# A change to a kernel

A Trainium2 kernel in raw Bass. Each change is traced through the code before it is run; then its result is given, and at the end why.

## The inputs

From the reference program:

~~~python
kernel_name = 'mk_hybrid_d1_jaxref_r4_8e6346'
~~~

The reference program's inputs, by name, type and shape:

~~~text
L0_attn_a_x: float32 [16, 512, 256]
L0_attn_a_time_maa_x: float32 [1, 1, 256]
L0_attn_a_time_maa_w: float32 [1, 1, 256]
L0_attn_a_time_maa_k: float32 [1, 1, 256]
L0_attn_a_time_maa_v: float32 [1, 1, 256]
L0_attn_a_time_maa_r: float32 [1, 1, 256]
L0_attn_a_maa_w1: float32 [256, 128]
L0_attn_a_maa_w2: float32 [4, 32, 256]
L0_attn_a_decay_w1: float32 [256, 64]
L0_attn_a_decay_w2: float32 [64, 256]
L0_attn_a_time_decay: float32 [1, 1, 256]
L0_attn_a_time_faaaa: float32 [1, 16, 1, 1, 16]
L0_attn_a_Wr: float32 [256, 256]
L0_attn_a_Wk: float32 [256, 256]
L0_attn_a_Wv: float32 [256, 256]
L0_attn_a_Wo: float32 [256, 256]
L0_attn_a_ln_g: float32 [256]
L0_attn_a_ln_b: float32 [256]
L0_attn_b_Wq: float32 [256, 256]
L0_attn_b_Wk: float32 [256, 256]
L0_attn_b_Wv: float32 [256, 256]
L0_attn_b_Wb: float32 [256, 8]
L0_attn_b_ln_w: float32 [256]
L0_attn_b_ln_b: float32 [256]
L0_ffn_router_weight: float32 [16, 256]
L0_ffn_e_bias: float32 [16]
L0_ffn_gate_w: float32 [16, 128, 256]
L0_ffn_up_w: float32 [16, 128, 256]
L0_ffn_down_w: float32 [16, 256, 128]
L0_ffn_sh_gate_w: float32 [256, 256]
L0_ffn_sh_up_w: float32 [256, 256]
L0_ffn_sh_down_w: float32 [256, 256]
~~~

## The kernel

This version passes the check below. Parts that the changes do not touch are left out, as marked.

~~~python
import concourse.bass as bass
from concourse import mybir
from contextlib import ExitStack
B, T, C = 16, 512, 256
P = 128
NT = T // P
NH = C // P
E, EH = 16, 128
NS = 2
NE = NS + E
RH, RN, RQ = 16, 16, 64
DH, DN, DQ = 8, 32, 32
EPS = 1e-5
BIG = 1e9
FULL = 2.0 ** 15
XS = FULL / C ** 0.5
ROUTE = 2.5
# ... lines 18 to 26 stand in the diff
        if e > 0:
            yield from (("d", e - 1, 0), ("d", e - 1, 1))
    yield from (("d", NE - 1, 0), ("d", NE - 1, 1))
def merged(stages, counts):
# ... lines 31 to 49 left out
            2, 4, 2, 0, 4, 0, 4, 2,
            2, 4, 2, 0, 4, 0, 4, 2, 4, 0, 0]
def stages_b():
# ... lines 53 to 68 stand in the diff
    for step in order:
        for named in stages:
            if step[0] in named:
                named[step[0]](*step[1:])
def hybrid_layers(nc, x, maa, maa_w1, maa_w2, decay_w1, decay_w2, time_decay, u_col, w_rkvo, ln_a,
# ... lines 74 to 79 left out
    with ctx:
        copies = [0]
        def sb(name, shape, dt=f32, stack=ctx):
            if stack is not ctx:
                name = f"{name}_{copies[0]}"
            return stack.enter_context(nc.sbuf_tensor(name, shape, dt))
        f16 = mybir.dt.float16
        WG, WU = (sb(n, [P, 2, NH, NE * EH], f16) for n in ("WG", "WU"))
        WD = sb("WD", [EH, 2, NE, C], f16)
# ... lines 89 to 100 left out
        WKV, WQB = sb("WKV", [P, NH, 2 * C]), sb("WQB", [P, NH, C + DH])
        LNB = sb("LNB", [P, 2, C])
        K32 = {k: sb("c_" + k, [P, n]) for k, n in CONST32.items() if k != "lane_eye"}
        K16 = {k: sb("c_" + k, [P, n], bf16) for k, n in CONST16.items()}
        XR, X1, X2, X3 = (sb(n, [P, NT, C]) for n in ("XR", "X1", "X2", "X3"))
# ... lines 106 to 112 stand in the diff
        MAT = sb("MAT", [P, DQ, DQ])
        DW2, TD = (MAT[0:64, 8 * k:8 * k + 8, :].rearrange("p a b -> p (a b)") for k in range(2))
        a_dram = nc.dram_tensor("a_scratch", (P, DQ, DQ), f32).ap()
        t_dram = nc.dram_tensor("t_scratch", (P, DQ, DQ), f32).ap()
        ident, identb = K32["ident"], K16["identb"]
        banks = [ctx.enter_context(nc.psum_tensor(f"bank{i}", [P, 512], f32)) for i in range(8)]
# ... lines 119 to 121 left out
        def sem(name):
            sems[name] = ctx.enter_context(nc.semaphore(name))
            return sems[name]
        loaded = sem("loaded")
        n_var, n_rstd = sem("norm_var"), sem("norm_rstd")
        d_chain, p_chain, a_chain = sem("dve_chain"), sem("pool_chain"), sem("act_chain")
# ... lines 128 to 135 stand in the diff
            "ffn_gate", "ffn_up", "ffn_spread", "ffn_tanh", "ffn_gate_read", "ffn_hidden", "ffn_down"))
        f_res, f_out = sem("ffn_result"), sem("ffn_stored")
        filled = sem("ring_filled")
        emptied = [sem(f"ring{i}_emptied") for i in range(3)]
        x_in = sem("x_loaded")
        r_xt, r_xx = sem("r_xt"), sem("r_xx")
        f_eq = sem("ffn_equals")
        r_mixin, r_m, r_half, r_mixed, r_proj = (sem(n) for n in ("r_mix_in", "r_tanh", "r_half_mixed", "r_mixed", "r_projected"))
        r_dt, r_we, r_dec, r_ws = (sem(n) for n in ("r_decay_tanh", "r_rate", "r_decays", "r_chunk_decay"))
        r_k, r_v, r_r, r_kt, r_prod, r_rx = (sem(n) for n in ("r_k", "r_v", "r_rT", "r_kT", "r_product", "r_spread"))
        r_wm, r_e, r_p, r_kw, r_s, r_kv = (sem(n) for n in ("r_rate_masked", "r_weights", "r_scores", "r_kw", "r_state", "r_kv"))
        r_yn, r_yt, r_used = (sem(n) for n in ("r_y_norm", "r_yT", "r_scores_used"))
        r_yv, r_yr = sem("r_y_var"), sem("r_y_rstd")
        r_wx = sem("r_rate_by_channel")
        d_xt, d_vb, d_kb, d_vbb = (sem(n) for n in ("d_xt", "d_values_silu", "d_keys_by_beta", "d_values_by_beta"))
        d_ov, d_or, d_kc = sem("d_out_var"), sem("d_out_rstd"), sem("d_k_copied")
        d_zero, d_kx = sem("d_spread_cleared"), sem("d_keys_spread")
        d_qk, d_sq, d_ss, d_rn, d_kh, d_pt, d_turn, d_exp, d_a, d_st = (sem(n) for n in (
# ... lines 154 to 161 stand in the diff
        def end_block():
            copies[0] += 1
            nc.sync.sem_clear(every_sem)
# ... lines 165 to 167 left out
            def link(ins):
                count[0] += 1
                ins.then_inc(chain, 1)
                eng.wait_ge(chain, count[0])
            return link
        with nc.Block() as block:
            staged = ExitStack()
            G32, U32 = (sb(n, [P, NH, NE * EH], f32, staged) for n in ("g32", "u32"))
            SQ = WD[:, :, :, :].rearrange("p s e n -> p (s e n)").bitcast(f32).rearrange("p (a n) -> p a n", a=NH)
            D32 = sb("d32", [EH, NE, C], f32, staged)
            ONE = sb("one", [P, 1], f32, staged)
# ... lines 179 to 184 left out
            def _(sp):
                sp.dma_start(G32[:, :, :], gate.rearrange("(a p) n -> p a n", p=P)).then_inc(w_in[0], 16)
# ... lines 187 to 205 left out
                at = 0
                for k, cols in CONST32.items():
                    dst = INV[:, :, :].rearrange("p a b -> p (a b)") if k == "lane_eye" else K32[k][:, :]
                    sp.dma_start(dst, c32[:, at:at + cols]).then_inc(loaded, 16)
                    at += cols
                    n += 16
                at = 0
                for k, cols in CONST16.items():
                    sp.dma_start(K16[k][:, :], c16[:, at:at + cols]).then_inc(loaded, 16)
# ... lines 215 to 221 left out
                sp.sem_inc(x_in, 1)
                for weights in w_in:
                    sp.wait_ge(weights, 16)
            @block.tensor
# ... lines 226 to 236 stand in the diff
                pe.transpose(banks[1][0:2 * NE, 0:P], NM[:, :], ident[:, :]).then_inc(w_norm, 1)
                pe.wait_ge(w_max, 1)
                pe.matmul(banks[2][:, 0:2 * NE], MB[:, :], ident[0:2 * NE, 0:2 * NE], start=True, stop=True)\
                  .then_inc(w_norm, 1)
                pe.wait_ge(w_turn, 2)
                pe.transpose(banks[3][0:1, 0:P], DM[:, :], ident[:, :]).then_inc(w_norm, 1)
                pe.wait_ge(w_max, 2)
                pe.matmul(banks[4][:, 0:1], DXB[:, :], ident[0:1, 0:1], start=True, stop=True).then_inc(w_norm, 1)
            @block.scalar
            def _(act):
                act.wait_ge(w_in[0], 16)
                act.activation(SQ[:, :, :], G32[:, :, :], ACT.Square).then_inc(w_sq, 1)
                act.wait_ge(w_in[1], 16)
# ... lines 250 to 259 stand in the diff
                act.copy(WD[:, 0, :, :], D32[:, :, :]).then_inc(w_hi, 1)
            @block.gpsimd
            def _(pool):
# ... lines 263 to 269 stand in the diff
                pool.wait_ge(p_chain, 2)
                pool.wait_ge(x_in, 1)
                pool.wait_ge(w_root, 1)
                for m in range(2):
                    last = pool.tensor_tensor(RN_[:, m * NE:m * NE + NE], N2[:, m * NE:m * NE + NE],
                                              K32["nhalf"][:, 0:NE], ALU.pow)
                last.then_inc(p_chain, 1)
                for n, (w16, w32) in enumerate(((WG[:, :, :, :], G32[:, :, :]), (WU[:, :, :, :], U32[:, :, :]))):
                    pool.wait_ge(w_hi, n + 1)
                    pool.tensor_tensor(w16[:, 1], w32, w16[:, 0], ALU.subtract).then_inc(w_lo, 1)
                    if n == 0:
                        pool.wait_ge(w_root, 2)
                        pool.tensor_tensor(DR[:, :], DB[:, :], K32["nhalf"][:, 0:1], ALU.pow).then_inc(p_chain, 1)
# ... lines 283 to 288 stand in the diff
                link(dve.tensor_reduce(DWM[64:65, :], TD[0:1, :].rearrange("p (h n) -> p h n", n=RN), AX.X, ALU.add))
                dve.tensor_scalar(DWM[0:64, :], DWM[0:64, :], 1.0 / RN, None, ALU.mult)
                dve.tensor_scalar(DWM[64:65, :], DWM[64:65, :], 1.0 / RN, None, ALU.mult)
                for a in range(NH):
                    dve.tensor_scalar(UB[:, a, :], K32["same16"][:, :], UC[:, a:a + 1], None, ALU.mult)
                dve.wait_ge(w_norm, 2)
                dve.tensor_scalar(N2[:, :], banks[0][:, 0:2 * NE], TINY, None, ALU.max).then_inc(w_root, 1)
                dve.wait_ge(w_root, 1)
                dve.wait_ge(p_chain, 3)
                dve.tensor_tensor(NM[:, :], N2[:, :], RN_[:, :], ALU.mult).then_inc(w_turn, 1)
                dve.wait_ge(w_turn, 1)
                link(dve.tensor_tensor(NN[:, 0:NE], NM[:, 0:NE], NM[:, NE:], ALU.mult))
                link(dve.tensor_tensor(RR[:, 0:NE], RN_[:, 0:NE], RN_[:, NE:], ALU.mult))
                dve.wait_ge(w_norm, 3)
                link(dve.tensor_reduce(MX[:, :], banks[1][0:2 * NE, 0:P], AX.X, ALU.max))
                dve.tensor_copy(MB[:, :], MX[:, :].to_broadcast([2 * NE, P])).then_inc(w_max, 1)
                dve.wait_ge(w_norm, 4)
                link(dve.tensor_scalar(MS[:, :], banks[2][:, 0:2 * NE], 1.0 / FULL, None, ALU.mult))
                link(dve.reciprocal(RS[:, :], MS[:, :]))
                g4, u4 = (w[:, :, :].rearrange("p a (e n) -> p a e n", n=EH) for w in (G32, U32))
                def scale(w4, m):
                    for a in range(NH):
# ... lines 311 to 321 stand in the diff
                dve.tensor_scalar(FH[:, :], FH[:, :], 0.5 * HS / (XS * XS), None, ALU.mult)
# ... lines 323 to 328 stand in the diff
                dve.tensor_copy(DXB[:, :], DX[0:1, :].to_broadcast([1, P])).then_inc(w_max, 1)
                dve.wait_ge(w_norm, 6)
# ... lines 331 to 337 stand in the diff
                dve.wait_ge(w_hi, 3)
                dve.tensor_tensor(WD[:, 1, :, :], D32[:, :, :], WD[:, 0, :, :], ALU.subtract).then_inc(w_lo, 1)
# ... lines 340 to 343 left out
        def measure(dve, link, src, tiles):
# ... lines 345 to 351 left out
            dve.tensor_scalar(ve[:, a:b, 0], mv[:, a:b, 1], EPS, None, ALU.add).then_inc(n_var, 1)
        def standardise(dve, link, src, dst, tiles, turn):
            a, b = tiles
            dve.wait_ge(n_rstd, turn)
# ... lines 356 to 362 left out
        def root(pool, tiles, turn):
            a, b = tiles
            pool.wait_ge(n_var, turn)
            pool.tensor_tensor(ve[:, a:b, 1], ve[:, a:b, 0], K32["nhalf"][:, 0:b - a], ALU.pow).then_inc(n_rstd, 1)
            pool.wait_ge(n_rstd, turn)
        class Ffn:
            def __init__(self, tag, src, dst, stack, spare=None, lo_on_pool=True):
                self.lo_on_pool = lo_on_pool
                def t(n, shape, dt=f32):
                    return sb(f"{tag}_{n}", shape, dt, stack)
# ... lines 373 to 376 left out
                self.lt = t("lt", [E, T])
                self.sc, self.scb, self.gs, self.rk, self.wt, self.cw = (
# ... lines 379 to 385 stand in the diff
                for a, bank in enumerate((YA, YB)):
                    for t in range(NT):
                        last = pe.transpose(bank[:, t * P:t * P + P], NF[:, t, a * P:a * P + P], ident[:, :])
# ... lines 389 to 455 left out
            def act_gate(self, act, e, a):
# ... lines 457 to 461 left out
                act.activation(self.th[:, :], GB[:, :], ACT.Tanh, scale=FG[:, e:e + 1]).then_inc(f_tanh, 1)
            def act_hi(self, act, e):
# ... lines 464 to 466 left out
                act.copy(self.hp[:, e % 2, 0, :], self.h[:, :]).then_inc(f_hi, 1)
# ... lines 468 to 471 left out
            def lo(self, eng, e):
# ... lines 473 to 485 left out
            def dve_ranks(self, dve, link, values, n, low, ranks_out):
                v = values.rearrange("p (t e) -> p t e", e=n)
                mine = v.unsqueeze(3).to_broadcast([P, NT, n, n])
                other = v.unsqueeze(2).to_broadcast([P, NT, n, n])
                gt, eq = self.gt[:, :, 0:n, 0:n], self.eq[:, :, 0:n, 0:n]
                dve.tensor_tensor(gt, other, mine, ALU.is_gt)
                link(dve.tensor_tensor(eq, other, mine, ALU.is_equal))
                lo = low.rearrange("p (a b) -> p a b", b=n).unsqueeze(1).to_broadcast([P, NT, n, n])
                link(dve.tensor_tensor(eq, eq, lo, ALU.mult))
                link(dve.tensor_tensor(gt, gt, eq, ALU.add))
                link(dve.tensor_reduce(ranks_out.rearrange("p (t e) -> p t e", e=n), gt, AX.X, ALU.add))
            def dve_rank_groups(self, dve, link):
# ... lines 498 to 500 left out
                sc4 = self.sc[:, :].rearrange("p (t e) -> p t e", e=E)
                link(dve.tensor_tensor(self.scb[:, :].rearrange("p (t e) -> p t e", e=E), sc4,
                                       EB[:, :].unsqueeze(1).to_broadcast([P, NT, E]), ALU.add))
                g4 = self.scb[:, :].rearrange("p (g e) -> p g e", e=4)
                dve.tensor_tensor(self.pair[:, :, 0:3], g4[:, :, 0:3], g4[:, :, 1:4], ALU.add)
# ... lines 506 to 517 stand in the diff
                link(dve.tensor_reduce(self.sum[:, 0:NT], cw4, AX.X, ALU.add))
                link(dve.tensor_scalar(self.sum[:, 0:NT], self.sum[:, 0:NT], 1e-20, None, ALU.add))
                link(dve.reciprocal(self.sum[:, NT:], self.sum[:, 0:NT]))
                link(dve.tensor_tensor(cw4, cw4, self.sum[:, NT:].unsqueeze(2).to_broadcast([P, NT, E]), ALU.mult))
# ... lines 522 to 526 left out
                dve.tensor_copy(C3[:, :, 2 * E:3 * E], cw4).then_inc(f_c3, 1)
# ... lines 528 to 549 left out
            def dve_out(self, dve):
                dve.wait_ge(f_dn, NE)
                for n, bank in enumerate((YA, YB)):
                    dve.scalar_tensor_tensor(self.dst[:, 2 * n:2 * n + 2, :], bank[:, :].rearrange("p (t c) -> p t c", c=C),
                                             FO[:, :], self.src[:, 2 * n:2 * n + 2, :], ALU.mult, ALU.add).then_inc(f_res, 1)
# ... lines 555 to 560 left out
        def rwkv_ffn(rwkv_to=X1, ffn_rows=(X3, X3), norm_row=True, stores=()):
# ... lines 562 to 566 left out
            with ExitStack() as stack:
                def t(n, shape, dt=f32):
                    return sb("a_" + n, shape, dt, stack)
                if rwkv:
# ... lines 571 to 579 left out
                    RX = t("rx", [P, NH, 8, P])
# ... lines 581 to 586 left out
                if ffn_on:
                    spare = [RX[:, a, :, :].rearrange("p h n -> p (h n)") for a in range(NH)] if rwkv else None
# ... lines 589 to 597 left out
                TURN = turns([name for step in ORDER_A for name in fills(step)])
                def bank(name):
                    return RING[TURN[name] % 3]
                def take(pe, name):
                    n = TURN[name]
                    if n >= 3:
                        pe.wait_ge(emptied[n % 3], n // 3)
                    return RING[n % 3]
                def wait_fill(eng, name):
                    eng.wait_ge(filled, TURN[name] + 1)
                    return bank(name)
                def empty(name):
                    return emptied[TURN[name] % 3]
                with nc.Block() as block:
# ... lines 612 to 620 left out
                    def _(pe):
# ... lines 622 to 669 left out
                        def decays():
# ... lines 671 to 675 left out
                            for i in range(NT):
                                for a in range(NH):
                                    rates = WX[:, i * C + a * P:i * C + a * P + P]
                                    at = 128 + a * 8 + 2 * i
# ... lines 680 to 695 left out
                        def scores(i):
                            pe.wait_ge(r_kt, 2)
                            pe.wait_ge(r_rx, 2 * i + 2)
                            for a in range(NH):
                                b = take(pe, ("score", i, a))
                                for c in range(2):
                                    at = i * P + c * RQ
# ... lines 703 to 705 left out
                        def carried(i, c):
                            b, at = bank(("y", i)), i * P + c * RQ
# ... lines 708 to 712 left out
                        def intra(i):
# ... lines 714 to 716 left out
                            for c in range(2):
                                rows = slice(c * RQ, c * RQ + RQ)
# ... lines 719 to 753 left out
                        stages = dict(mix_in=mix_in, mix_first=mix_first, mix=mix, use=use, decay_rates=decay_rates,
# ... lines 755 to 758 left out
                    def _(act):
# ... lines 760 to 821 left out
                        stages = dict(mix_in=mix_in, mix_first=mix_first, use=use, decay_rates=decay_rates, decays=decays,
# ... lines 823 to 825 left out
                    def _(dve):
# ... lines 827 to 909 left out
                        stages = dict(mix_in=mix_in, mix=mix, decay_rates=decay_rates, scores=scores,
# ... lines 911 to 914 left out
                    def _(pool):
# ... lines 916 to 923 left out
                        def spread(i):
# ... lines 925 to 932 left out
                        def decayed(i):
# ... lines 934 to 938 left out
                            for c in range(2):
                                rows = slice(c * RQ, c * RQ + RQ)
# ... lines 941 to 965 left out
                            pool.tensor_tensor(yve[:, i, 1:2], yve[:, i, 0:1], K32["nhalf"][:, 0:1], ALU.pow)\
# ... lines 967 to 972 left out
                        stages = dict(decays=decays, prep=prep, scores=scores, inter=inter, turn_y=turn_y,
# ... lines 974 to 977 left out
        def delta_ffn(delta_to=X3, ffn_rows=(X1, X2), load_row=None, store_row=None):
# ... lines 979 to 981 left out
            with ExitStack() as stack:
                def t(n, shape, dt=f32):
                    return sb("b_" + n, shape, dt, stack)
# ... lines 985 to 991 stand in the diff
                    TMP = QX[:, :, :, :].rearrange("p a h n -> p (a h n)").rearrange("p (c j) -> p c j", j=DQ)
                    AS = t("as", [P, 2, C])
                    PT = t("pT", [P, NT, DH, DQ])
                    TI = t("ti", [P, NT, DH, DQ])
                    S = t("s", [P, NH, P])
                    O = ND
                spare = [v.rearrange("p a b -> p (a b)") for v in
                         (MAT[:, :, :], TI[:, :, :, :].rearrange("p t h j -> p (t h) j"))] if delta else None
                ffn = Ffn("fb", *ffn_rows, stack, spare)
# ... lines 1001 to 1007 stand in the diff
                    n = TURN[name]
                    if n >= 3:
                        pe.wait_ge(emptied[n % 3], n // 3)
                    return RING[n % 3]
                def wait_fill(eng, name):
                    eng.wait_ge(filled, TURN[name] + 1)
                    return RING[TURN[name] % 3]
                def empty(name):
                    return emptied[TURN[name] % 3]
                def uses(k):
                    return len([n for n in TURN.values() if n % 3 == k])
                with nc.Block() as block:
                    @block.sync
                    def _(sp):
# ... lines 1022 to 1044 left out
                        for c in range(4):
                            for i in range(NT):
                                sp.dma_start(TI[32 * c:32 * c + 32, i, :, :], t_v[c][:, i, :, :]).then_inc(d_tld, 16)
                        sp.wait_ge(d_tld, 16 * 16)
                    @block.tensor
                    def _(pe):
                        def project_in():
                            for a in range(NH):
# ... lines 1053 to 1055 left out
                                last.then_inc(filled, 1)
                        def project(i):
# ... lines 1058 to 1061 left out
                            last.then_inc(filled, 1)
# ... lines 1063 to 1066 left out
                            last.then_inc(filled, 1)
                        def turn(i):
                            pe.wait_ge(d_kh, i + 1)
                            b = take(pe, ("t1", i))
                            for a in range(NH):
                                pe.transpose(b[:, a * P:a * P + P], Q[:, i, a * P:a * P + P], ident[:, :])
                                last = pe.transpose(b[:, C + a * P:C + a * P + P], KH[:, i, a * P:a * P + P], ident[:, :])
                            last.then_inc(filled, 1)
# ... lines 1075 to 1081 stand in the diff
                            pe.wait_ge(d_kx, 4 * i + 4)
                            pe.wait_ge(d_exp, i + 1)
                            b = take(pe, ("ap", i))
                            for c in range(4):
                                rows, toks = slice(32 * c, 32 * c + 32), slice(i * P + 32 * c, i * P + 32 * c + 32)
                                for a in range(NH):
                                    pe.matmul(b[rows, a * P:a * P + P], KBT[:, a, toks], KX[:, a, :, rows], start=True, stop=True)
                                    last = pe.matmul(b[rows, C + a * P:C + a * P + P], KHT[:, a, toks], QX[:, a, :, rows],
                                                     start=True, stop=True)
                            last.then_inc(filled, 1)
                        def key_state(g):
                            rows, toks = slice(32 * (g % 4), 32 * (g % 4) + 32), slice(g * 32, g * 32 + 32)
# ... lines 1094 to 1115 stand in the diff
                                pe.wait_ge(d_os, i)
                            for a in range(NH):
                                pe.matmul(outputs(g)[:, a * P:a * P + P], QT[:, a, g * 32:g * 32 + 32], S[:, a, :],
                                          start=a == 0, stop=False)
                        def values(g):
# ... lines 1121 to 1124 left out
                            if c == 3:
                                last.then_inc(d_o, 1)
                        def update(g):
                            i, c = g // 4, g % 4
                            pe.wait_ge(d_vs, g + 1)
                            if g < 15:
                                for a in range(NH):
                                    last = pe.matmul(SP[:, a * P:a * P + P], KH[:, i, a * P:a * P + P],
                                                     VP[:, c, a * P:a * P + P], start=g == 0 and a == 0,
                                                     stop=True, skip_group_check=True)
# ... lines 1135 to 1142 stand in the diff
                        link = linker(act, a_chain)
                        def project_in():
                            for a in range(NH):
                                b = wait_fill(act, f"x{a}")
                                act.copy(XT[:, a, :], b[:, :]).then_inc(d_xt, 1)
                                act.wait_ge(d_xt, a + 1)
                                act.sem_inc(empty(f"x{a}"), 1)
                        def project(i):
# ... lines 1151 to 1153 left out
                            act.activation(SQ[:, :], b[:, 0:C], ACT.Square).then_inc(d_sq, 1)
                            if i >= 2:
                                act.wait_ge(d_vbb, i - 1)
                            act.copy(KH[:, i, :], b[:, 0:C]).then_inc(d_kc, 1)
# ... lines 1158 to 1160 left out
                            act.copy(Q[:, i, :], b[:, 0:C]).then_inc(d_qk, 1)
                            act.wait_ge(d_qk, i + 1)
                            act.sem_inc(empty(("qb", i)), 1)
                        def turn(i):
                            b = wait_fill(act, ("t1", i))
                            toks = slice(i * P, i * P + P)
                            act.copy(QT[:, :, toks], b[:, 0:C].rearrange("p (a n) -> p a n", a=NH)).then_inc(d_turn, 1)
                            act.copy(KHT[:, :, toks], b[:, C:2 * C].rearrange("p (a n) -> p a n", a=NH)).then_inc(d_turn, 1)
                            if i == 0:
                                act.wait_ge(d_zero, 1)
                            else:
                                act.wait_ge(filled, TURN["ap", i - 1] + 1)
                            for h in range(4):
                                rows = slice(DN * h, DN * h + DN)
# ... lines 1175 to 1178 left out
                            act.sem_inc(empty(("t1", i)), 1)
                            b = wait_fill(act, ("t2", i))
                            act.copy(KBT[:, :, toks], b[:, 0:C].rearrange("p (a n) -> p a n", a=NH)).then_inc(d_turn, 1)
                            act.wait_ge(d_turn, 3 * i + 3)
                            act.sem_inc(empty(("t2", i)), 1)
                        def pairs(i):
                            b = wait_fill(act, ("ap", i))
# ... lines 1186 to 1201 stand in the diff
                    def _(dve):
                        link = linker(dve, d_chain)
                        def project(i):
# ... lines 1205 to 1211 left out
                            dve.tensor_tensor(VB[:, i, :], b[:, C:2 * C], SG[:, i % 2, 0:C], ALU.mult).then_inc(d_vb, 1)
                            dve.wait_ge(d_vb, i + 1)
                            dve.sem_inc(empty(("kv", i)), 1)
                            dve.wait_ge(d_kc, i + 1)
                            dve.wait_ge(d_rn, i + 1)
                            kh = KH[:, i, :].rearrange("p (h n) -> p h n", n=DN)
                            dve.tensor_tensor(kh, kh, SS[:, i, 1, :].unsqueeze(2).to_broadcast([P, DH, DN]), ALU.mult)\
                               .then_inc(d_kh, 1)
                        def pairs(i):
# ... lines 1221 to 1226 left out
                            dve.sem_inc(empty(("ap", i)), 1)
                        def invert(r):
                            if r == 1:
                                link(dve.memset(S[:, :, :], 0.0))
                                dve.sem_inc(d_s, 1)
# ... lines 1232 to 1236 left out
                                                         MAT[:, r, a:r].unsqueeze(1).to_broadcast([P, b - a, r - a]), ALU.mult)
                            link(last)
                            for a, b in parts:
# ... lines 1240 to 1252 stand in the diff
                                dve.tensor_tensor(S[:, :, :], SP[:, 0:C].rearrange("p (a n) -> p a n", a=NH),
                                                  K32["same32"][:, :].unsqueeze(1).to_broadcast([P, NH, P]), ALU.mult)\
                                   .then_inc(d_s, 1)
                        def finish(i, part):
                            o = O[:, i, :]
                            if part == 0:
                                dve.wait_ge(d_os, i + 1)
                                link(dve.bn_stats(ostats[:, i, :], o))
                                link(dve.bn_aggr(omv[:, i, :], ostats[:, i, :]))
                                dve.tensor_scalar(ove[:, i, 0:1], omv[:, i, 1:2], EPS, None, ALU.add).then_inc(d_ov, 1)
# ... lines 1263 to 1272 left out
                                measure(dve, link, delta_to, (i, i + 1))
                            else:
                                standardise(dve, link, delta_to, NF, (i, i + 1), x3_turn(i))
# ... lines 1276 to 1282 stand in the diff
                    @block.gpsimd
                    def _(pool):
                        def project(i):
                            pool.wait_ge(d_ss, i + 1)
# ... lines 1287 to 1295 stand in the diff
                            vb = VB[:, i, :].rearrange("p (h n) -> p h n", n=DN)
                            pool.tensor_tensor(vb, vb, beta, ALU.mult).then_inc(d_vbb, 1)
                        def turn(i):
                            pool.wait_ge(d_turn, 3 * i + 1)
                            if i >= 1:
                                pool.wait_ge(filled, TURN["ap", i - 1] + 1)
                            toks = slice(i * P, i * P + P)
# ... lines 1303 to 1310 left out
                                pool.tensor_tensor(ove[:, i, 1:2], ove[:, i, 0:1], K32["nhalf"][:, 0:1], ALU.pow)\
# ... lines 1312 to 1316 left out
                        stages = dict(project=project, turn=turn, finish=finish)
# ... lines 1318 to 1364 left out
def constants():
# ... lines 1366 to 1368 left out
    same = chunk[:, None] == chunk[None, :]
    eye = np.eye(P)
    mats = {
# ... lines 1372 to 1374 left out
        "earlier": q[:, None] < np.arange(RQ)[None, :],
        "chunks": -(chunk[:, None] == np.arange(2)[None, :]).astype(np.float32),
        "heads8": p[:, None] // RN == np.arange(8)[None, :],
        "same16": p[:, None] // RN == p[None, :] // RN,
# ... lines 1379 to 1386 stand in the diff
    c32 = np.concatenate([np.asarray(mats[k], np.float32) for k in CONST32], 1)
# ... lines 1388 to 1394 stand in the diff
    import concourse.bacc as bacc
    from concourse.bass_utils import run_bass_kernel_spmd as run
    i = {k[3:]: np.asarray(v) for k, v in inputs.items()}
    def halves(v):
# ... lines 1399 to 1402 left out
    c32, c16 = constants()
# ... lines 1404 to 1430 left out
~~~

## The check

Each version is built for the chip and then run in the instruction-level simulator with its race detector on. The run must end, and the outputs must be finite and agree with the reference within bounds. A version can fail by a data race, a semaphore race, a deadlock, NaN or inf, wrong values, a read of memory that it has not written, or a refusal by the build. The simulator fills memory that was never written with NaN and refuses most reads of bytes that still belong to an earlier tile.

## Change 1, to the kernel above

~~~diff
--- before.py
+++ after.py
@@ -18,9 +18,8 @@
 HS = FULL / (C * ROUTE)
 TINY = 1e-30
 CONST32 = {"ident": 128, "before": 128, "after": 128, "earlier": RQ, "chunks": 2, "heads8": 8,
-           "same16": 128, "same32": 128, "heads4": 4, "causal": DQ, "group_low": 16,
-           "expert_low": 256, "nhalf": 32, "lane_eye": DQ * DQ}
-CONST16 = {"identb": 128, "forbid": 512, "pick": E * P}
+           "same16": 128, "same32": 128, "heads4": 4, "causal": DQ, "nhalf": 32, "lane_eye": DQ * DQ}
+CONST16 = {"identb": 128, "forbid": 512, "pick": E * P, "group_low": 16, "expert_low": 256}
 def experts_in_order():
     for e in range(NE):
         yield from (("g", e, 0), ("g", e, 1), ("u", e, 0), ("u", e, 1))
@@ -53,16 +52,16 @@
     s = [("project_in",), ("ffn_turn",), ("project", 0), ("route",), ("project", 1), ("turn", 0), ("rank_groups",),
          ("project", 2), ("pairs", 0), ("turn", 1), ("project", 3), ("pairs", 1), ("turn", 2), ("rank_experts",),
          ("pairs", 2), ("turn", 3), ("pairs", 3), ("weigh",), ("parts",)]
-    s += [("invert", r) for r in range(1, DQ)] + [("norm_x",)]
+    s += [("invert", r) for r in range(1, DQ)] + [("norm_x",), ("apply", 0), ("apply", 1)]
     for g in range(T // DQ + 5):
         if g < T // DQ:
-            s += [("key_state", g), ("solve", g), ("update", g)]
+            s += [("key_state", g), ("query", g), ("update", g)]
         if g >= 8 and g % 4 == 0:
             s += [("finish", g // 4 - 2, 4)]
         if 4 <= g < 20:
             s += [("finish", g // 4 - 1, g % 4)]
     return s
-COUNTS_B = [0, 0, 0, 0, 2, 0, 2, 0, 2, 0, 2, 0, 0, 1, 0, 4, 0, 0, 3] + [1] * 11 + [2] * 20 + [10]
+COUNTS_B = [0, 0, 0, 0, 2, 0, 2, 0, 2, 0, 2, 0, 0, 1, 0, 4, 0, 0, 3] + [1] * 11 + [2] * 20 + [10, 0, 0]
 COUNTS_B += [n for g in range(21) for n in [1, 0, g % 3 == 1] * (g < 16) + [0] * (g >= 8 and g % 4 == 0) + [0] * (4 <= g < 20)]
 ORDER_A, ORDER_B = merged(stages_a(), COUNTS_A), merged(stages_b(), COUNTS_B)
 def follow(order, *stages):
@@ -106,7 +105,6 @@
         NR, NF, ND = (sb(n, [P, NT, C]) for n in ("NR", "NF", "ND"))
         stats, mv, ve = sb("stats", [P, NT, 6]), sb("mv", [P, NT, 2]), sb("ve", [P, NT, 2])
         KWP = sb("KWP", [P, 2, C])
-        RP = sb("RP", [P, 4, C])
         VP = sb("VP", [P, 4, C])
         INV = sb("INV", [P, DQ, DQ])
         C3 = sb("C3", [P, NT, P], bf16)
@@ -128,8 +126,8 @@
         f_tr, f_xt, f_xh, f_xl = (sem(n) for n in ("ffn_transposed", "ffn_xt", "ffn_xt_hi", "ffn_xt_lo"))
         f_hi, f_lo = sem("ffn_hidden_hi"), sem("ffn_hidden_lo")
         w_in = [sem(n) for n in ("gate_loaded", "up_loaded", "down_loaded")]
-        w_sq, w_norm, w_root, w_turn, w_max, w_all, w_scaled, w_hi, w_lo, w_dsq = (sem("w_" + n) for n in (
-            "squares", "norms", "roots", "turned", "maxima", "spread", "scaled", "hi", "lo", "down_squares"))
+        w_sq, w_norm, w_root, w_turn, w_max, w_all, w_scaled, w_hi, w_lo, w_dsq, w_half = (sem("w_" + n) for n in (
+            "squares", "norms", "roots", "turned", "maxima", "spread", "scaled", "hi", "lo", "down_squares", "halves"))
         f_lg, f_th, f_lt, f_c3, f_ct, f_cs = (sem(n) for n in (
             "ffn_logits", "ffn_logit_tanh", "ffn_logit_turned", "ffn_parts", "ffn_parts_turned", "ffn_parts_ready"))
         f_g, f_u, f_c, f_tanh, f_gd, f_h, f_dn = (sem(n) for n in (
@@ -154,8 +152,8 @@
             "d_evacuated", "d_squares", "d_sums", "d_rnorm", "d_keys", "d_causal", "d_turned", "d_spread", "d_pairs", "d_pairs_stored_even"))
         d_stores = [d_st, sem("d_pairs_stored_odd")]
         d_mat, d_inv, d_tst, d_tld = (sem(n) for n in ("d_problems", "d_inverse", "d_inverse_stored", "d_inverse_loaded"))
-        d_ks, d_r, d_v, d_vs, d_up, d_s, d_o, d_os = (sem(n) for n in (
-            "d_key_state", "d_rhs", "d_solved", "d_values", "d_updated", "d_state", "d_out", "d_out_read"))
+        d_wk, d_ks, d_vs, d_up, d_s, d_o, d_os = (sem(n) for n in (
+            "d_keys_solved", "d_key_state", "d_values", "d_updated", "d_state", "d_out", "d_out_read"))
         numbers = [s.num for s in sems.values()]
         assert numbers == list(range(numbers[0], numbers[0] + len(numbers)))
         every_sem = range(numbers[0], numbers[-1] + 1)
@@ -226,11 +224,10 @@
             def _(pe):
                 pe.wait_ge(p_chain, 1)
                 for m in range(2):
-                    pe.wait_ge(w_sq, m + 1)
+                    pe.wait_ge(w_half, m + 1)
                     for e in range(NE):
-                        for a in range(NH):
-                            last = pe.matmul(banks[0][:, m * NE + e:m * NE + e + 1], SQ[:, a, e * EH:e * EH + EH],
-                                             ONE[:, :], start=a == 0, stop=a == NH - 1)
+                        last = pe.matmul(banks[0][:, m * NE + e:m * NE + e + 1], SQ[:, 0, e * EH:e * EH + EH],
+                                         ONE[:, :], start=True, stop=True)
                     last.then_inc(w_norm, 1)
                 pe.wait_ge(x_in, 1)
                 pe.wait_ge(w_turn, 1)
@@ -250,10 +247,10 @@
                 act.wait_ge(w_norm, 1)
                 act.activation(SQ[:, :, :], U32[:, :, :], ACT.Square).then_inc(w_sq, 1)
                 act.wait_ge(w_scaled, 1)
-                act.copy(WG[:, 0, :, :], G32[:, :, :]).then_inc(w_hi, 1)
-                act.wait_ge(w_scaled, 2)
                 act.activation(SQ[:, :, :].rearrange("p a n -> p (a n)"), D32[:, :, :].rearrange("p e n -> p (e n)"),
                                ACT.Square).then_inc(w_dsq, 1)
+                act.wait_ge(w_scaled, 2)
+                act.copy(WG[:, 0, :, :], G32[:, :, :]).then_inc(w_hi, 1)
                 act.wait_ge(w_scaled, 3)
                 act.copy(WU[:, 0, :, :], U32[:, :, :]).then_inc(w_hi, 1)
                 act.wait_ge(w_scaled, 4)
@@ -263,7 +260,6 @@
                 pool.memset(ONE[:, :], 1.0)
                 pool.memset(W2[:, :, :], 0.0).then_inc(p_chain, 1)
                 pool.memset(KWP[:, :, :], 0.0)
-                pool.memset(RP[:, :, :], 0.0)
                 pool.memset(VP[:, :, :], 0.0)
                 pool.memset(C3[:, :, :], 0.0)
                 pool.memset(DWM[:, :], 0.0).then_inc(p_chain, 1)
@@ -283,6 +279,9 @@
             @block.vector
             def _(dve):
                 link = linker(dve, d_chain)
+                for m in range(2):
+                    dve.wait_ge(w_sq, m + 1)
+                    dve.tensor_tensor(SQ[:, 0, :], SQ[:, 0, :], SQ[:, 1, :], ALU.add).then_inc(w_half, 1)
                 dve.wait_ge(x_in, 1)
                 dve.wait_ge(p_chain, 2)
                 link(dve.tensor_reduce(DWM[0:64, :], DW2[:, :].rearrange("p (h n) -> p h n", n=RN), AX.X, ALU.add))
@@ -311,11 +310,10 @@
                         last = dve.tensor_tensor(w4[:, a], w4[:, a], RS[:, m * NE:m * NE + NE].unsqueeze(2)
                                                  .to_broadcast([P, NE, EH]), ALU.mult)
                     last.then_inc(w_scaled, 1)
-                scale(g4, 0)
                 dve.wait_ge(w_in[2], 16)
                 dve.tensor_tensor(D32[:, :, :], D32[:, :, :], NN[:, 0:NE].unsqueeze(2).to_broadcast([P, NE, C]), ALU.mult)\
                    .then_inc(w_scaled, 1)
-                scale(u4, 1)
+                scale(g4, 0)
                 dve.tensor_scalar(FG[:, :], MS[:, 0:NE], 0.5 / XS, None, ALU.mult)
                 link(dve.tensor_tensor(FH[:, :], MS[:, 0:NE], MS[:, NE:], ALU.mult))
                 link(dve.tensor_tensor(FH[:, :], FH[:, :], RR[:, 0:NE], ALU.mult))
@@ -323,6 +321,7 @@
                 dve.wait_ge(w_dsq, 1)
                 link(dve.tensor_reduce(DM[:, :], SQ[:, :, :].rearrange("p a n -> p (a n)"), AX.X, ALU.max))
                 dve.sem_inc(w_turn, 1)
+                scale(u4, 1)
                 dve.wait_ge(w_norm, 5)
                 link(dve.tensor_reduce(DX[0:1, :], banks[3][0:1, 0:P], AX.X, ALU.max))
                 link(dve.tensor_scalar(DX[0:1, :], DX[0:1, :], TINY, None, ALU.max))
@@ -331,7 +330,6 @@
                 dve.tensor_copy(DB[:, :], banks[4][:, 0:1]).then_inc(w_root, 1)
                 dve.wait_ge(p_chain, 4)
                 link(dve.tensor_scalar(DR[:, :], DR[:, :], FULL, None, ALU.mult))
-                dve.wait_ge(w_scaled, 3)
                 dve.tensor_scalar(D32[:, :, :], D32[:, :, :], DR[:, :], None, ALU.mult).then_inc(w_scaled, 1)
                 link(dve.reciprocal(FO[:, :], DR[:, :]))
                 dve.tensor_scalar(FO[:, :], FO[:, :], 1.0 / HS, None, ALU.mult)
@@ -379,7 +377,7 @@
                     t(n, [P, NT * E]) for n in ("sc", "scb", "gs", "rk", "wt", "cw"))
                 self.pair, self.sum = t("pair", [P, NT * 4, 6]), t("sum", [P, 2 * NT])
                 spare = spare or (t("gt", [P, 1024])[:, :], t("eq", [P, 1024])[:, :])
-                self.gt, self.eq = (v.rearrange("p (t a b) -> p t a b", a=E, b=E) for v in spare)
+                self.gt, self.eq = (v.bitcast(bf16)[:, 0:NT * E * E].rearrange("p (t a b) -> p t a b", a=E, b=E) for v in spare)
                 self.x32 = spare[0].rearrange("p (a t) -> p a t", a=NH)
                 self.c3t = t("c3t", [P, T], bf16)
             def pe_turn(self, pe):
@@ -506,12 +504,12 @@
                 dve.tensor_tensor(self.pair[:, :, 3:5], g4[:, :, 0:2], g4[:, :, 2:4], ALU.add)
                 link(dve.tensor_tensor(self.pair[:, :, 5:6], g4[:, :, 0:1], g4[:, :, 3:4], ALU.add))
                 link(dve.tensor_reduce(self.gs[:, 0:16], self.pair[:, :, :], AX.X, ALU.max))
-                self.dve_ranks(dve, link, self.gs[:, 0:16], 4, K32["group_low"][:, :], self.rk[:, 0:16])
+                self.dve_ranks(dve, link, self.gs[:, 0:16], 4, K16["group_low"][:, :], self.rk[:, 0:16])
                 link(dve.tensor_scalar(self.gs[:, 16:32], self.rk[:, 0:16], 1.5, None, ALU.is_lt))
                 link(dve.tensor_tensor(self.wt[:, :].rearrange("p (g e) -> p g e", e=4), g4,
                                        self.gs[:, 16:32].unsqueeze(2).to_broadcast([P, 16, 4]), ALU.mult))
             def dve_rank_experts(self, dve, link):
-                self.dve_ranks(dve, link, self.wt[:, :], E, K32["expert_low"][:, :], self.rk[:, :])
+                self.dve_ranks(dve, link, self.wt[:, :], E, K16["expert_low"][:, :], self.rk[:, :])
             def dve_weigh(self, dve, link):
                 link(dve.scalar_tensor_tensor(self.cw[:, :], self.rk[:, :], 3.5, self.sc[:, :], ALU.is_lt, ALU.mult))
                 cw4 = self.cw[:, :].rearrange("p (t e) -> p t e", e=E)
@@ -985,7 +983,7 @@
                 if delta:
                     XT = t("xt", [P, NH, T])
                     ostats, omv, ove = (t(n, [P, NT, k]) for n, k in (("ost", 6), ("omv", 2), ("ove", 2)))
-                    Q, KH, KB, VB = t("q", [P, NT, C]), t("kh", [P, NT, C]), t("kb", [P, 2, C]), t("vb", [P, NT, C])
+                    Q, KH, KB, VB = t("q", [P, NT, C]), t("kh", [P, NT, C]), t("kb", [P, NT, C]), t("vb", [P, NT, C])
                     SQ, SG, SS = t("sq", [P, C]), t("sg", [P, 2, C + DH]), t("ss", [P, NT, 2, DH])
                     QT, KHT, KBT = t("qT", [P, NH, T]), t("khT", [P, NH, T]), t("kbT", [P, NH, T])
                     QX, KX = t("qx", [P, NH, 4, P]), t("kx", [P, NH, 4, P])
@@ -1001,7 +999,7 @@
                 def fills(step):
                     n = step[1] if len(step) > 1 else None
                     return {"project_in": ["x0", "x1"], "project": [("kv", n), ("qb", n)],
-                            "turn": [("t1", n), ("t2", n)], "pairs": [("ap", n)]}.get(step[0], [])
+                            "turn": [("t1", n), ("t2", n)], "pairs": [("ap", n)], "apply": [("wk", n), ("wv", n)]}.get(step[0], [])
                 TURN = turns([name for step in ORDER_B for name in fills(step)])
                 KS, OB, SP = RING
                 def take(pe, name):
@@ -1075,7 +1073,7 @@
                             b = take(pe, ("t2", i))
                             pe.wait_ge(d_kb, i + 1)
                             for a in range(NH):
-                                last = pe.transpose(b[:, a * P:a * P + P], KB[:, i % 2, a * P:a * P + P], ident[:, :])
+                                last = pe.transpose(b[:, a * P:a * P + P], KB[:, i, a * P:a * P + P], ident[:, :])
                             last.then_inc(filled, 1)
                         def pairs(i):
                             pe.wait_ge(d_turn, 3 * i + 3)
@@ -1094,22 +1092,38 @@
                             if g == 0:
                                 for k in range(3):
                                     pe.wait_ge(emptied[k], uses(k))
+                                pe.wait_ge(d_wk, NT)
                             pe.wait_ge(d_s, g + 1)
                             for a in range(NH):
                                 last = pe.matmul(KS[rows, a * P:a * P + P], KBT[:, a, toks], S[:, a, :], start=True, stop=True)
                             last.then_inc(d_ks, 1)
+                        def apply(n):
+                            if n == 0:
+                                pe.wait_ge(d_tld, 16 * 16)
+                                pe.wait_ge(d_vbb, NT)
+                            b = take(pe, ("wk", n))
+                            for j in range(2):
+                                for c in range(4):
+                                    rows = slice(32 * c, 32 * c + 32)
+                                    for h in range(DH):
+                                        at = j * C + (h // 4) * P + 32 * c
+                                        last = pe.matmul(b[32 * (h % 4):32 * (h % 4) + 32, at:at + 32],
+                                                         KB[rows, 2 * n + j, 32 * h:32 * h + 32], TI[rows, 2 * n + j, h, :],
+                                                         start=True, stop=True)
+                            last.then_inc(filled, 1)
+                            b = take(pe, ("wv", n))
+                            for j in range(2):
+                                for c in range(4):
+                                    rows = slice(32 * c, 32 * c + 32)
+                                    for h in range(DH):
+                                        at = j * C + 32 * h
+                                        last = pe.matmul(b[rows, at:at + 32], TI[rows, 2 * n + j, h, :],
+                                                         VB[rows, 2 * n + j, 32 * h:32 * h + 32], start=True, stop=True)
+                            last.then_inc(filled, 1)
                         def outputs(g):
                             return OB[32 * (g % 4):32 * (g % 4) + 32, 0:C]
-                        def solve(g):
+                        def query(g):
                             i, c = g // 4, g % 4
-                            rows = slice(32 * c, 32 * c + 32)
-                            pe.wait_ge(d_r, g + 1)
-                            if g == 0:
-                                pe.wait_ge(d_tld, 16 * 16)
-                            for h in range(DH):
-                                last = pe.matmul(KS[rows, C + 32 * h:C + 32 * h + 32], TI[:, i, h, :],
-                                                 RP[:, c, 32 * h:32 * h + 32], start=True, stop=True)
-                            last.then_inc(d_v, 1)
                             if c > 0:
                                 values(g - 1)
                             elif i > 0:
@@ -1135,8 +1149,8 @@
                                 last.then_inc(d_up, 1)
                             if c == 3:
                                 values(g)
-                        stages = dict(project_in=project_in, project=project, turn=turn, pairs=pairs, key_state=key_state,
-                                      solve=solve, update=update)
+                        stages = dict(project_in=project_in, project=project, turn=turn, pairs=pairs, apply=apply,
+                                      key_state=key_state, query=query, update=update)
                         follow(ORDER_B, ffn.on_tensor(pe) if ffn else {}, stages if delta else {})
                     @block.scalar
                     def _(act):
@@ -1186,16 +1200,19 @@
                             if i >= 2:
                                 act.wait_ge(d_stores[i % 2], 64 * (i // 2))
                             act.copy(AS[:, i % 2, :], b[:, 0:C]).then_inc(d_a, 1)
-                        def solve(g):
-                            c = g % 4
-                            rows = slice(32 * c, 32 * c + 32)
-                            act.wait_ge(d_v, g + 1)
-                            act.copy(VP[rows, c, :], KS[rows, C:2 * C]).then_inc(d_vs, 1)
+                        def apply(n):
+                            b = wait_fill(act, ("wk", n))
+                            for j in range(2):
+                                toks = slice((2 * n + j) * P, (2 * n + j) * P + P)
+                                act.copy(KBT[:, :, toks], b[:, j * C:j * C + C].rearrange("p (a n) -> p a n", a=NH))\
+                                   .then_inc(d_wk, 1)
+                            act.wait_ge(d_wk, 2 * n + 2)
+                            act.sem_inc(empty(("wk", n)), 1)
                         def update(g):
                             if g % 4 == 3:
                                 act.wait_ge(d_o, g // 4 + 1)
                                 act.copy(O[:, g // 4, :], OB[:, 0:C]).then_inc(d_os, 1)
-                        stages = dict(project_in=project_in, project=project, turn=turn, pairs=pairs, solve=solve,
+                        stages = dict(project_in=project_in, project=project, turn=turn, pairs=pairs, apply=apply,
                                       update=update)
                         follow(ORDER_B, ffn.on_scalar(act) if ffn else {}, stages if delta else {})
                     @block.vector
@@ -1240,13 +1257,15 @@
                                 last = dve.tensor_reduce(INV[:, a:b, r], TMP[:, a:b, a:r], AX.X, ALU.add, negate=True)
                             last.then_inc(d_inv, 1)
                             dve.wait_ge(d_inv, r)
+                        def apply(n):
+                            b = wait_fill(dve, ("wv", n))
+                            link(dve.tensor_copy(VB[:, 2 * n:2 * n + 2, :], b[:, :].rearrange("p (t c) -> p t c", c=C)))
+                            dve.sem_inc(empty(("wv", n)), 1)
                         def key_state(g):
                             i, c = g // 4, g % 4
                             rows = slice(32 * c, 32 * c + 32)
                             dve.wait_ge(d_ks, g + 1)
-                            if g == 0:
-                                dve.wait_ge(d_vbb, NT)
-                            dve.tensor_tensor(RP[rows, c, :], VB[rows, i, :], KS[rows, 0:C], ALU.subtract).then_inc(d_r, 1)
+                            dve.tensor_tensor(VP[rows, c, :], VB[rows, i, :], KS[rows, 0:C], ALU.subtract).then_inc(d_vs, 1)
                         def update(g):
                             if g < 15:
                                 dve.wait_ge(d_up, g + 1)
@@ -1276,7 +1295,7 @@
                         def norm_x():
                             dve.wait_ge(x_in, 16)
                             normalise(dve, link, XR, NR, (0, NT), 1)
-                        stages = dict(project=project, pairs=pairs, invert=invert, key_state=key_state, update=update,
+                        stages = dict(project=project, pairs=pairs, invert=invert, apply=apply, key_state=key_state, update=update,
                                       finish=finish)
                         always = {"norm_x": norm_x} if loads else {}
                         follow(ORDER_B, ffn.on_vector(dve, link) if ffn else {}, stages if delta else {}, always)
@@ -1287,9 +1306,7 @@
                             pool.tensor_tensor(SS[:, i, 1, :], SS[:, i, 0, :], K32["nhalf"][:, 0:DH], ALU.pow).then_inc(d_rn, 1)
                             beta = SG[:, i % 2, C:C + DH].unsqueeze(2).to_broadcast([P, DH, DN])
                             pool.wait_ge(d_kh, i + 1)
-                            if i >= 2:
-                                pool.wait_ge(filled, TURN["t2", i - 2] + 1)
-                            pool.tensor_tensor(KB[:, i % 2, :].rearrange("p (h n) -> p h n", n=DN),
+                            pool.tensor_tensor(KB[:, i, :].rearrange("p (h n) -> p h n", n=DN),
                                                KH[:, i, :].rearrange("p (h n) -> p h n", n=DN), beta, ALU.mult)\
                                 .then_inc(d_kb, 1)
                             pool.wait_ge(d_vb, i + 1)
@@ -1379,8 +1396,6 @@
         "same32": p[:, None] // DN == p[None, :] // DN,
         "heads4": p[:, None] // DN == np.arange(4)[None, :],
         "causal": np.arange(DQ)[None, :] >= (p % DQ)[:, None],
-        "group_low": np.tile((np.arange(4)[None, :] < np.arange(4)[:, None]).reshape(1, -1), (P, 1)),
-        "expert_low": np.tile((np.arange(E)[None, :] < np.arange(E)[:, None]).reshape(1, -1), (P, 1)),
         "nhalf": np.full((P, 32), -0.5),
         "lane_eye": np.tile(np.eye(DQ).reshape(1, -1), (P, 1)),
     }
@@ -1388,7 +1403,9 @@
     forbid = np.where(np.arange(RQ)[None, :] <= q[:, None], -BIG, 0.0)
     pick = [(p[:, None] % E == e) & (p[:, None] < 3 * E) & np.ones((1, P), bool) for e in range(E)]
     b16 = mybir.dt.np(mybir.dt.bfloat16)
-    c16 = np.concatenate([eye, np.tile(forbid, (1, 8)), np.concatenate(pick, 1)], 1).astype(b16)
+    group_low = np.tile((np.arange(4)[None, :] < np.arange(4)[:, None]).reshape(1, -1), (P, 1))
+    expert_low = np.tile((np.arange(E)[None, :] < np.arange(E)[:, None]).reshape(1, -1), (P, 1))
+    c16 = np.concatenate([eye, np.tile(forbid, (1, 8)), np.concatenate(pick, 1), group_low, expert_low], 1).astype(b16)
     return np.ascontiguousarray(c32), np.ascontiguousarray(c16)
 def kernel(**inputs):
     import numpy as np
~~~

### Trace

1. The diff, in order.
- CONST32/CONST16: `group_low` and `expert_low` move to bf16.
- `stages_b`, `COUNTS_B`: `apply` 0 and 1 follow `norm_x`; `solve` becomes `query`.
- `RP`, its memset, `d_r` and `d_v` go; `w_half` and `d_wk` come.
- Setup block: DVE folds the `SQ` halves, PE does one matmul per expert, and the D32, g4, u4 scalings are reordered.
- `Ffn.gt/eq` become bf16 views of `spare`.
- `KB` grows from 2 to NT slots and the wait on `t2` goes.
- `fills`: `wk`, `wv` join the ring.
- PE, ACT and DVE get `apply`; DVE `key_state` writes `VP` directly.
- `constants()` follows the move.

2. Constants. The c16 loop reads columns in dict order: 128, 512, 2048, 16, 256. The new concatenation is eye 128, forbid 64*8 = 512, pick 16*128 = 2048, then group_low 16 and expert_low 256. These agree. c32 is built by key order, so dropping two keys shifts both sides together. The values 0 and 1 are exact in bf16. The DRAM declarations are left out.

3. Counts. The first part of `stages_b` has 19 entries, then 31 inverts, `norm_x` and two applies. `COUNTS_B` has 19, 11+20, then `[10, 0, 0]`. Each g below 16 still contributes its three steps (key_state, query, update), besides any finish. No misalignment.

4. Square sums. ACT squares G32 and raises `w_sq` to 1. DVE waits 1, adds `SQ[:, 1]` into `SQ[:, 0]`, and raises `w_half`. PE waits `w_half` 1, reads 18 blocks and raises `w_norm`. ACT overwrites SQ only after `w_norm` 1, which lies after the DVE add and the PE reads. The second trip repeats with 2. Could this DVE wait, now ahead of `x_in`, block its own suppliers? ACT needs `w_in` and `w_norm` 1; PE needs `p_chain` 1 from two memsets on Pool. None needs later DVE work. The in-place add has identical input and output addresses. Each output column of bank 0 is a complete start/stop product, so clearing bits cannot lose a sum.

5. Scaling order. `w_scaled` is now D32 = 1, g4 = 2, u4 = 3, final D32 = 4. ACT waits 1 and squares D32 into SQ, then 2 copies G32, 3 copies U32, 4 copies D32. All increments are DVE's. SQ's earlier readers finished: DVE passed `w_norm` 2 before D32's scaling. The removed `wait_ge(w_scaled, 3)` guarded D32's read after its own earlier write; `dve.wait_ge(w_dsq, 1)` now does that, because ACT raised `w_dsq` only after `w_scaled` 1 and after reading D32. D32's scaling reads NN, whose `link` waited for it. SQ aliases WD: the copy into `WD[:, 0]` waits for 4, after the linked reduce of SQ. Pool waits `w_hi` 1, then `w_root` 2. ACT reaches the G32 copy without Pool's later work, and so does DVE `w_root` 2, through PE and ACT's `w_dsq`. No cycle.

6. Rank views. `spare` is 1024 f32 per partition; bitcast gives 2048 bf16, and 4*16*16 = 1024 are kept. Flags, their product and sum are 0 or 1, exact in bf16. The reduce writes f32 `rk`, so no low-precision accumulation output arises. `x32` keeps the f32 view.

7. Algebra. The old code solved `TI^T (VB - KBT^T S)`. The new code forms `W^T[k, j] = sum KB[p, k] TI[p, j]` and `TI^T VB`. For h = 5, c = 2, j = 1 the `wk` output is partitions 32..63, columns 256 + 128 + 64 = 448..479. ACT copies columns 256..511 as (a n) into tokens of tile 2n+1: a = 1, n = 64..95, the right head half and chunk. For h = 0 and h = 7 the ends are 0..31 and partitions 96..127. `wv` writes rows of chunk c, columns j*256 + 32h, and DVE reads them as (t c). Correct.

8. Ring. Fills before: 2 + 8 + 8 + 4 = 22. So `wk0` is 22 (slot 1), `wv0` 23 (slot 2), `wk1` 24 (slot 0), `wv1` 25 (slot 1). `wv1` waits `emptied[1]` >= 8, met by turns 1, 4, ..., 22; the last is ACT's release of `wk0`. ACT reaches it after `d_wk` 2. `uses(k)` counts the new names, giving 9, 9, 8, all released. PE waits `d_tld` 256 earlier than before, but SP's loads depend on DVE's inverts, which precede apply in DVE's order.

9. Overwrites. `KBT` is rewritten by ACT after `filled` for `wk`, raised behind all `pairs` matmuls in PE order; ACT's earlier KBT writes were waited on through `d_turn`. `d_wk` reaches 4 = NT, and `key_state(0)` waits for it. `VB` is written by Pool; PE waits `d_vbb` 4, and DVE writes after `filled` for `wv`, so the removed DVE wait is covered, and `link` covers the later DVE reads. `KB` in NT slots is never reused within the call, and `turn` waited for all four `d_kb`.

10. Recurrence. `key_state(g)`: PE waits `d_s` g+1, DVE waits `d_ks` g+1, writes `VP[rows, c]` and raises `d_vs`. Does PE still read VP from g-4? `values(g-4)` is issued in `query(g-3)` or `update`, before `key_state(g)`; matmuls complete in program order, so `d_ks` covers it. At g = 0, VP's other rows are zeros from Pool. `update(g)` waits `d_vs` g+1 at g = 15 too. `query` reads S after `d_s`; DVE replaces S after `d_up`, later in PE order. KS is rewritten only after `d_s` advances behind DVE's read. At g = 15, `d_s` is 1 + 15 = 16, enough.

11. New operand form: K = 32 slices, `KB[rows, ...]` and `TI[rows, ...]`, both starting at partition 32c, with outputs at 0, 32, 64 or 96. The Trainium skill's tensor-engine page allows tile positions at those four starts when they match the operands. PSUM output at 96 is already used by `outputs(g)`.

12. Row tiles. In `wk`, c = 0, h = 4 and c = 1, h = 0 both write quadrant 0 of one bank from different row tiles, only four matmuls apart. The Trainium skill's PSUM page says such writes can collide on silicon, and that software must order them. Here only PE queue order stands between them. The columns are disjoint, and each is a complete product. `wv` pairs row tile c with quadrant c, so it is free of this. Whether the simulator's detector treats two PE writes as unordered is not settled by any printed line. This stays open.

13. Space: RP frees 4096 bytes per partition, KB adds 2048, and constants shrink by 544. No growth.

14. Weighing. Synchronisation, algebra and counts close. The riskiest access is the overwriting of `KBT`, closed by `b = wait_fill(act, ("wk", n))`. The remaining doubt is the row-tile writes of `wk`, a bank conflict if the check models it. The forecast is a pass, with that reservation.

Verdict before the run: it passes the check (chance of passing: 63 in 100).

### Result

The version failed with a data race.

~~~text
PsumBankConflict: PSUM bank conflict (core 0): PE WRITE(bank6) and the earlier PE WRITE(bank6) both use PSUM bank 6, partitions 0-31, and nothing orders them: the earlier instruction is PE instruction #1511 and engine PE is only synchronized with PE instructions through #1484. PSUM collision: two Tensor Engine matmuls from different row tiles (stationary operands at SBUF partitions 0 and 32, tiling mode 32x32) write the same PSUM bank quadrant (partitions 0-31 and 0-31) without ordering. The PE array runs different row tiles of one tiling mode concurrently; on trn2 this is NRT error 1004 (PSUM_COLLISION) at 4 or more fp32 columns per matmul and silently wrong sums at 1-2 columns.
Prior Instruction I-3738 :  PE Matmult out=[dt.float32@bank6_set+128:[[512, 32], [1, 32]]] in=[dt.float32@b_ti_6_set+128:[[1024, 32], [1, 32]], dt.float32@b_kb_6_set+128:[[1024, 32], [1, 32]]] start_tensor_calc=True stop_tensor_calc=True tile_size=(32, 32) tile_position=(0, 0) 
Current Instruction I-3742 :  PE Matmult out=[dt.float32@bank6_set+32:[[512, 32], [1, 32]]] in=[dt.float32@b_ti_6_set+32768:[[1024, 32], [1, 32]], dt.float32@b_kb_6_set+32768:[[1024, 32], [1, 32]]] start_tensor_calc=True stop_tensor_calc=True tile_size=(32, 32) tile_position=(32, 0) 
~~~

## Trying a fix

Step 12 found this and left it open. PE #1511 is `wk` with c = 1, h = 0, row tile 32; the earlier write is c = 0, h = 4. Both hit bank6, partitions 0-31. Each change of c needs a completion wait, including across j; `wv` keeps its quadrants apart.

~~~diff
--- before.py
+++ after.py
@@ -153,6 +153,6 @@
         d_stores = [d_st, sem("d_pairs_stored_odd")]
         d_mat, d_inv, d_tst, d_tld = (sem(n) for n in ("d_problems", "d_inverse", "d_inverse_stored", "d_inverse_loaded"))
-        d_wk, d_ks, d_vs, d_up, d_s, d_o, d_os = (sem(n) for n in (
-            "d_keys_solved", "d_key_state", "d_values", "d_updated", "d_state", "d_out", "d_out_read"))
+        d_wk, d_wr, d_ks, d_vs, d_up, d_s, d_o, d_os = (sem(n) for n in (
+            "d_keys_solved", "d_row_tile_done", "d_key_state", "d_values", "d_updated", "d_state", "d_out", "d_out_read"))
         numbers = [s.num for s in sems.values()]
         assert numbers == list(range(numbers[0], numbers[0] + len(numbers)))
@@ -1103,7 +1103,9 @@
                                 pe.wait_ge(d_vbb, NT)
                             b = take(pe, ("wk", n))
-                            for j in range(2):
-                                for c in range(4):
-                                    rows = slice(32 * c, 32 * c + 32)
+                            for c in range(4):
+                                rows = slice(32 * c, 32 * c + 32)
+                                if c > 0:
+                                    pe.wait_ge(d_wr, 3 * n + c)
+                                for j in range(2):
                                     for h in range(DH):
                                         at = j * C + (h // 4) * P + 32 * c
@@ -1111,4 +1113,6 @@
                                                          KB[rows, 2 * n + j, 32 * h:32 * h + 32], TI[rows, 2 * n + j, h, :],
                                                          start=True, stop=True)
+                                if c < 3:
+                                    last.then_inc(d_wr, 1)
                             last.then_inc(filled, 1)
                             b = take(pe, ("wv", n))
~~~

With c outermost, each row tile finishes both j halves before the next starts. `d_wr` rises by three per call, so the waits are 1, 2, 3 and then 4, 5, 6; the last group still raises `filled`. Every wait names an increment issued earlier on PE, so none blocks. Bank reuse is ordered by `take`. The new costs are one semaphore, the waits between row tiles and a changed issue order. A later fault in the new recurrence, hidden so far, is the main risk. Chance of passing: 85 in 100.

The patched version passed the check.

The run confirms that the check accepts the new order within `wk`; the patched version was not run on a chip. The cause misreads one number: the message says "the earlier instruction is PE instruction #1511", so #1511 is the write with c = 0, h = 4, not the one with c = 1. The patch cures the fault. It gives up overlap between row tiles within `wk`, even where their quadrants differ. `wv` needs no such mend.

## Why change 1 failed

The Trainium skill's PSUM page decides the case: different row tiles may not write one bank × quadrant at the same time, and software has to order them. A chip would be harmed: the page gives error 1004 at four or more columns, and these matmuls write 32.

The passing kernel's `solve` contracted over all 128 partitions (`TI[:, i, h, :]`, zero-padded `RP`), so it had no separate row tiles.

The trace in hindsight. Step 12 found the right pair and then left it open: "Whether the simulator's detector treats two PE writes as unordered is not settled by any printed line." The rule it had just named was enough to forecast a failure, since the check runs with its race detector on and lists a data race among the failures. Its remark "The columns are disjoint, and each is a complete product" answers an accumulation risk, not a collision, which goes by bank and quadrant.

Step 11 accepted the 32-row slices as legal positions, which is true, but legality of position does not order the tiles.

Step 14 then wrote "Synchronisation, algebra and counts close", which is false for the synchronisation of `wk`. It named the `KBT` overwrite as the riskiest access and forecast a pass over a hazard already written down. Steps 3, 7 and 8 hold, and so does step 12's finding that `wv` is free of the fault. The patched version keeps the products and columns of `wk` and changes only their order and the waits between them.

To carry over. When a change slices matmul operands to 32-partition row tiles, list for each bank and quadrant which row tiles write it. If two of one tiling mode do, look for a completion wait or an explicit drain between them, since PE queue order and disjoint columns do not separate them.
